# A change to a kernel

A Trainium2 kernel in raw Bass. Each change is traced through the code before it is run; then its result is given, and at the end why.

## The inputs

From the reference program:

~~~python
kernel_name = 'mk_macaron_d2_jaxref_r8_3435a4'
~~~

The reference program's inputs, by name, type and shape:

~~~text
L0_attn_x: float32 [16, 256, 128]
L0_attn_wq: float32 [128, 1024]
L0_attn_wk_down: float32 [128, 64]
L0_attn_wv_down: float32 [128, 64]
L0_attn_wk_up: float32 [32, 128]
L0_attn_wv_up: float32 [32, 128]
L0_attn_wo: float32 [1024, 128]
L0_ffn_router_w: float32 [8, 128]
L0_ffn_expert_fc: float32 [8, 128, 512]
L0_ffn_expert_proj: float32 [8, 128, 512]
L1_attn_Wq: float32 [128, 128]
L1_attn_Wk: float32 [128, 32]
L1_attn_Wv: float32 [128, 32]
L1_attn_Wo: float32 [128, 128]
L1_ffn_router_w: float32 [32, 128]
L1_ffn_router_bias: float32 [32]
L1_ffn_gate_w: float32 [32, 128, 128]
L1_ffn_up_w: float32 [32, 128, 128]
L1_ffn_down_w: float32 [32, 128, 128]
L1_ffn_sgate_w: float32 [512, 128]
L1_ffn_sup_w: float32 [512, 128]
L1_ffn_sdown_w: float32 [128, 512]
~~~

## The kernel

This version passes the check below. Parts that the changes do not touch are left out, as marked.

~~~python
import numpy as np
import concourse.bass as bass
from concourse import mybir
from contextlib import ExitStack
F32, F16, BF16, I32, U32 = (mybir.dt.float32, mybir.dt.float16, mybir.dt.bfloat16, mybir.dt.int32,
                            mybir.dt.uint32)
ALU = mybir.AluOpType
ACT = mybir.ActivationFunctionType
AX = mybir.AxisListType
P = 128
D = 128
TOKENS = 4096
NT = TOKENS // P
GT = 4
NG = NT // GT
# ... lines 16 to 23 left out
        self.tag, self.E, self.K, self.J, self.H, self.parts = tag, E, K, J, H, parts
        self.tiles = NT // parts
        self.ET = E * self.tiles
        self.HC = H // P
        blocks = TOKENS * K // P // parts + E - 1
        self.part_steps = -(-blocks // J)
        self.part_steps += -self.part_steps % 4
        self.part_blocks = self.part_steps * J
        self.steps, self.blocks = self.part_steps * parts, self.part_blocks * parts
        self.YC = 0.5
        self.slot = [g % 4 for g in range(NG)] if K == 1 else [0, 1, 0, 1, 0, 1, 2, 3]
        self.turn = [self.slot[:g].count(u) for g, u in enumerate(self.slot)]
L0 = Moe("top1", E=8, K=1, J=2, H=512, parts=2)
L1 = Moe("top4", E=32, K=4, J=4, H=128, parts=2)
AREA_WORDS = 15360
SC = 4
EARLY = 4
# ... lines 41 to 44 left out
PHASES = ["moe0", "attn0", "moe0", "moe1", "attn1", "moe1"]
class Signal:
    def __init__(self, sem):
        self.sem, self.base = sem, 0
    def at(self, n):
        return self.sem, n + self.base
def stepped(eng, first, last, body, unroll=4):
# ... lines 52 to 59 left out
def wait(eng, signal, n):
    if not is_static(n) or n > 0:
        eng.wait_ge(*signal.at(n))
def build(nc, a, out, phases=None):
    phases = phases or PHASES
    ctx = ExitStack()
    with ctx:
        def sb(name, shape, dt):
            return ctx.enter_context(nc.sbuf_tensor(name, shape, dt))
        def signal(name):
            return Signal(ctx.enter_context(nc.semaphore(name)))
        X = sb("X", [P, NT * D], F32)
# ... lines 72 to 74 left out
        FC = [sb(f"FC{i}", [P, L0.E * 512], F16) for i in range(2)]
        PJ = sb("PJ", [P, L0.E * 512], F32)
# ... lines 77 to 85 left out
        TRI = sb("TRI", [P, P], F16)
        ONES = sb("ONES", [P, P], F16)
# ... lines 88 to 104 left out
        W4 = sb("W4", [P, NT, 4], F32)
        ZERO = sb("ZERO", [P, GT * D], F32)
        AREA = sb("AREA", [P, AREA_WORDS], F32)
        area_at = [0]
        def area(shape, dt, start=None):
            if start is not None:
                area_at[0] = start
            n = int(np.prod(shape))
            words = n if dt == F32 else -(-n // 2)
            v = AREA[:, area_at[0]:area_at[0] + words]
            area_at[0] += words
            assert area_at[0] <= AREA_WORDS
            v = v if dt == F32 else v.bitcast(dt)
            if len(shape) == 2:
                v = v.rearrange("p (a b) -> p a b", b=shape[1])
            if len(shape) == 3:
# ... lines 121 to 129 stand in the diff
        *OH, MH = (route_buffer(F16) for _ in range(5))
        route_own = (LG, EX, CUM, SLOT, PICK, OH, MH)
        LG = area([L0.E * NT], F32, 0)
# ... lines 133 to 138 stand in the diff
        HA = area([1024], F32)
        HF = area([2, 1024], F32)
# ... lines 141 to 146 stand in the diff
                          HF.rearrange("p a b -> p (a b)")]}
        QS = area([3, 2048], F16, 0)
# ... lines 149 to 164 left out
        OTB0 = area([512], F16)
        KS = XNH.rearrange("p (b v k) -> p b v k", v=KV, k=256)
        WST0 = PF[:, :, :].rearrange("p a b -> p (a b)")
# ... lines 168 to 191 stand in the diff
            return PS[:, b:b + n, :].rearrange("p b c -> p (b c)")
        query_rows = nc.dram_tensor("query_rows", [2, 2, P, KV * 256], F16, kind="Internal").ap()
        for L in (L0, L1):
# ... lines 195 to 204 left out
        ln_stat, ln_step = (signal("ln_" + n) for n in ("statistics", "steps"))
        ln_norm, ln_hi = signal("ln_normed"), signal("ln_hi")
        ln_tr = signal("ln_transposed")
        ln_xt = signal("ln_xt_ready")
# ... lines 209 to 214 left out
        sh_gu, sh_silu, sh_h, sh_y, sh_add = (signal(n) for n in (
# ... lines 216 to 218 left out
        bl_tr, bl_xhi, bl_xt, bl_up, bl_act, bl_h, bl_dn, bl_y, bl_st = (signal(n) for n in (
            "block_transposed", "block_x_hi", "block_xt", "block_up", "block_act", "block_hidden", "block_down",
            "block_y", "block_stored"))
        cb_got, cb_add = ([signal(f"combine_gathered{u}") for u in range(4)],
                                    [signal(f"combine_added{u}") for u in range(4)])
        cb_step = signal("combine_steps")
        cb_tile = [signal(f"last_group_gathered{j}") for j in range(GT)]
        cb_tstep = signal("last_group_steps")
# ... lines 227 to 242 left out
            sp.dma_start(BIAS[:, :], a["bias"]).then_inc(bias_loaded.sem, 16)
# ... lines 244 to 280 left out
        def split_vector(dve, first, last):
            for n, (src, hi, lo, m) in list(enumerate(splits))[first:last]:
                dve.wait_ge(*w_hi.at(n + 1))
                nc.vector.scalar_tensor_tensor(out=lo, in0=STG[:, n % 3, :m], scalar=SW, in1=hi,
                                               op0=ALU.mult, op1=ALU.subtract).then_inc(w_lo.sem, 1)
        class Chain:
            def __init__(self, eng, sig, n=0):
                self.eng, self.sig, self.n = eng, sig, n
            def __call__(self, ins):
                self.n += 1
# ... lines 291 to 299 stand in the diff
        def ln_base(k):
            for sig, n in LN_COUNTS.items():
                sig.base = k * n
            logits.base = NG * len([ph for ph in phases[:k] if ph in ("moe0", "moe1")])
        def ln_scales(link, t0, t1):
# ... lines 305 to 327 left out
        def ln_center(dve, g):
            for j in range(GT):
                t = g * GT + j
                ins = nc.vector.tensor_scalar(XN[:, t * D:(t + 1) * D], X[:, t * D:(t + 1) * D],
                                              MEAN[:, t:t + 1], RSTD[:, t:t + 1], ALU.subtract, ALU.mult)
            ins.then_inc(ln_norm.sem, 1)
        def centered(dve, g):
            for j in range(GT):
                t = g * GT + j
                ins = nc.vector.tensor_scalar(XN[:, t * D:(t + 1) * D], X[:, t * D:(t + 1) * D],
                                              MEAN[:, t:t + 1], RSTD[:, t:t + 1], ALU.subtract, ALU.mult)
                if j < GT - 1:
                    yield
            ins.then_inc(ln_norm.sem, 1)
            yield
        def ln_transpose(pe, g, at=0, by=2):
            pe.wait_ge(*ln_norm.at(g + 1))
            wait(pe, ln_xt, g + 1 - by)
            for j in range(GT):
                t = g * GT + j
                ins = nc.tensor.transpose(banks(at + g % by)[:, j * P:(j + 1) * P], XN[:, t * D:(t + 1) * D], IDF[:, :])
            ins.then_inc(ln_tr.sem, 1)
        def ln_half(act, g, at=0, by=2):
            act.wait_ge(*ln_tr.at(g + 1))
            nc.scalar.activation(XT[:, g * 2 * GC:g * 2 * GC + GC], banks(at + g % by), ACT.Copy
                                 ).then_inc(ln_hi.sem, 1)
        def ln_rest(dve, g, at=0, by=2):
            dve.wait_ge(*ln_hi.at(g + 1))
            nc.vector.tensor_tensor(XT[:, g * 2 * GC + GC:(g + 1) * 2 * GC], banks(at + g % by),
                                    XT[:, g * 2 * GC:g * 2 * GC + GC], ALU.subtract).then_inc(ln_xt.sem, 1)
        def ln_logits(pe, L, g, bank=None):
            pe.wait_ge(*ln_xt.at(g + 1))
# ... lines 360 to 366 left out
        def ln_vector(dve, first, link, g0=0):
            if first:
                with dve.Fori(0, NG) as g:
# ... lines 370 to 376 stand in the diff
                if g > g0:
                    ln_rest(dve, g - 1)
            ln_rest(dve, NG - 1)
        def ln_scalar(act, g0=0):
            for g in range(g0, NG):
                ln_half(act, g)
        def ln_tensor(pe, L, g0=0):
            if L:
                pe.wait_ge(*w_lo.at(FIRST if L is L0 else len(splits)))
# ... lines 386 to 392 left out
        def route_tensor(pe, L, parts):
            for q in parts:
                positions(pe, L, q)
                block_row(pe, q)
# ... lines 397 to 403 stand in the diff
        def block_row(pe, q):
            pe.wait_ge(*rt_bex.at(q + 1))
            wait(pe, rt_tab, q)
            nc.tensor.transpose(banks(6)[0:1, 0:P], BEX[:, :], IDF[:, :]).then_inc(rt_brow.sem, 1)
# ... lines 408 to 417 left out
        def block_table(dve, L, q):
            dve.wait_ge(*rt_brow.at(q + 1))
# ... lines 420 to 426 stand in the diff
            lg = LG[:, :ET].rearrange("p (t e) -> p t e", e=E)
            ex = EX[:, :ET].rearrange("p (t e) -> p t e", e=E)
# ... lines 429 to 519 left out
            if L is L1:
                def per_tile(buf):
# ... lines 522 to 528 stand in the diff
                yield from link(nc.vector.tensor_tensor(w4, w4, per_tile(ZSUM), ALU.mult))
                yield from link(nc.vector.reduce_sum(zs, w4, axis=AX.X))
# ... lines 531 to 536 left out
        def route_scalar(act, L, parts):
            if L is L1:
                for q in parts:
# ... lines 540 to 546 stand in the diff
            nc.gpsimd.tensor_tensor(SPARE[0:1, :], HALFNEG[0:1, 0:1], HALFNEG[0:1, 0:1], ALU.add)
        def keep_step(pool, q, chunk, sent_ahead):
            if q == 0 and chunk in (2, 3, 11):
                pool.wait_ge(*ln_xt.at(6))
# ... lines 551 to 556 left out
        def send_rows(L, n):
            t = n // L.K
            return nc.gpsimd.indirect_dma_start(
                out=L.xs[t // L.tiles], out_offset=bass.IndirectOffsetOnAxis(ap=ROWS[L.tag][:, n:n + 1], axis=0),
                in_=XN[:, t * D:(t + 1) * D], in_offset=None).then_inc(dp_sent[t // L.tiles].sem, 16)
        def dispatch_pool(pool, L, sent_ahead):
            pool.wait_ge(*filled[L.tag].at(16 * ZERO_PIECES[L.tag]))
            for n in range(4 * AHEAD if sent_ahead else 0, NT * L.K):
# ... lines 565 to 569 left out
                send_rows(L, n)
# ... lines 571 to 578 stand in the diff
            pe.wait_ge(*w_lo.at(len(splits)))
            pe.wait_ge(*w_down.at(48))
            pe.wait_ge(*rt_step.at(route_steps(L1) // 2 + 1))
            def up(g, j):
                wait(pe, sh_h, g * SC + j - 1)
# ... lines 584 to 587 left out
            def down(g):
                wait(pe, sh_h, g * SC + SC)
                wait(pe, sh_tc, g)
                for j in range(SC):
                    ins = nc.tensor.matmul(banks(4), SD[:, j * D:(j + 1) * D], HS[:, g % 2, j * GC:(j + 1) * GC],
                                           start=j == 0, stop=j == SC - 1)
                ins.then_inc(sh_t.sem, 1)
            def turned(g):
                wait(pe, sh_tc, g + 1)
                wait(pe, sh_add, g)
                for t in range(GT):
                    ins = nc.tensor.transpose(banks(7)[:, t * D:(t + 1) * D], turned_rows[:, t * P:(t + 1) * P],
# ... lines 600 to 606 stand in the diff
                        down(g - 1)
# ... lines 608 to 624 stand in the diff
                    for g in early + late:
                        ln_transpose(pe, g, 5)
# ... lines 627 to 631 left out
        def shared_scalar(act, half, k=None):
            def columns(g):
                wait(act, sh_t, g + 1)
                wait(act, sh_y, g)
                nc.scalar.activation(turned_rows, banks(4), ACT.Copy).then_inc(sh_tc.sem, 1)
# ... lines 637 to 643 stand in the diff
                    nc.scalar.activation(HA[:, (j % 2) * GC:(j % 2 + 1) * GC], banks(j % 2), ACT.Silu,
# ... lines 645 to 656 stand in the diff
                    for g in early + late:
                        ln_half(act, g, 5)
# ... lines 659 to 662 left out
        def shared_add(dve, g):
            dve.wait_ge(*sh_y.at(g + 1))
            x = X[:, bass.ds(g * GC, GC)]
            nc.vector.scalar_tensor_tensor(out=x, in0=banks(7), scalar=L1.YC, in1=x,
                                           op0=ALU.mult, op1=ALU.add).then_inc(sh_add.sem, 1)
        def shared_group_vector(dve, g, between=None):
            for j in range(SC):
# ... lines 670 to 672 left out
                nc.vector.scalar_tensor_tensor(out=HS[:, g % 2, j * GC:(j + 1) * GC], in0=banks(2 + j % 2),
                                               scalar=1.0 / (SX * SW), in1=HA[:, (j % 2) * GC:(j % 2 + 1) * GC],
# ... lines 675 to 681 stand in the diff
            dve.wait_ge(*bias_loaded.at(16))
            dve.wait_ge(*logits.at(NG))
            steps, due = route_part(dve, L1, 1, link, banks(3)[:, :L1.ET], due=SC), [0]
            next(steps)
            def between(n):
                for _ in range(5):
# ... lines 688 to 694 stand in the diff
            assert link.n == route_steps(L1)
        def blocks_sync(sp, L):
            sp.wait_ge(*rt_step.at(route_steps(L)))
            sp.wait_ge(*dp_sent[0].at(16 * L.tiles * L.K))
# ... lines 699 to 760 left out
            def down(s, u, ex):
                for j in range(L.J):
                    for w in down_weights(ex, j):
                        pe.lower_ap(w, for_matmul_weights=False)
                pe.wait_ge(*bl_h.at(s + 1))
                if not (is_static(s) and s < 2):
                    pe.wait_ge(*bl_y.at(s - 1))
                v = u % 2
                for j in range(L.J):
                    for c, w in enumerate(down_weights(ex, j)):
                        hc = (j * L.HC + c) * P
                        ins = nc.tensor.matmul(banks(6 + v)[:, j * D:(j + 1) * D], HF[:, v, hc:hc + P], w,
                                               start=c == 0, stop=c == L.HC - 1)
                ins.then_inc(bl_dn.sem, 1)
# ... lines 775 to 828 left out
            def down(s, u):
                ex = experts(u)
                weights = [WD[:, bass.ds(ex[j], D)] for j in range(L.J)]
                for w in weights:
                    pe.lower_ap(w, for_matmul_weights=False)
                pe.wait_ge(*bl_h.at(s + 1))
                if not (is_static(s) and s < 2):
                    pe.wait_ge(*bl_y.at(s - 1))
                for j, w in enumerate(weights):
                    ins = nc.tensor.matmul(banks(6 + u % 2)[:, j * D:(j + 1) * D],
                                           activations(u)[:, j * P:(j + 1) * P], w, start=True, stop=True)
                ins.then_inc(bl_dn.sem, 1)
# ... lines 841 to 955 left out
        def blocks_vector(dve, L, last):
# ... lines 957 to 961 left out
            def step(s, u):
# ... lines 963 to 971 left out
                nc.vector.scalar_tensor_tensor(out=HF[:, v, :HCOL], in0=banks(2 + 2 * v, 2), scalar=1.0 / (SX * SW),
                                               in1=HA[:, :HCOL], op0=ALU.mult, op1=ALU.mult).then_inc(bl_h.sem, 1)
# ... lines 974 to 976 left out
            if L.parts == 2:
                for s in range(L.part_steps, L.steps):
                    step(s, s % 4)
                    n = s - L.part_steps
                    if L is L1 and n % 6 > 1 and n > 6:
                        combine_rounds(dve, L, n // 6 - 1, last, [n % 6 - 2])
                    if L is L0 and n % 2 == 1 and n > 3:
# ... lines 984 to 1001 stand in the diff
                        out=slots[L.tag][u][:, c * D:(c + 1) * D], out_offset=None, in_=L.ys[g * GT // L.tiles],
                        in_offset=bass.IndirectOffsetOnAxis(ap=ROWS[L.tag][:, g * GK + c:g * GK + c + 1], axis=0)
                    ).then_inc(got.sem, 16)
                    if L is L0 and c == 3 and g < NG // 2:
                        pool.wait_ge(*got.at(16 * (L.turn[g] * GK + c + 1)))
        def combine_rounds(dve, L, g, last, rounds):
            u, GK = L.slot[g], GT * L.K
            if 0 in rounds:
                dve.wait_ge(*cb_got[u].at((L.turn[g] + 1) * (16 * GK)))
                dve.wait_ge(*sh_add.at(g + 1))
# ... lines 1012 to 1071 left out
        def combine_vector(dve, L, k, link, nxt):
            last = not k
# ... lines 1074 to 1078 left out
            if L is L0:
                for g in range(0, NG, 2):
# ... lines 1081 to 1093 left out
                    if nxt == "moe1" and g + 2 == NG // 2:
                        dve.wait_ge(*bl_dn.at(L0.steps))
                        ahead(L0, 1)
                        route_vector(dve, L1, [0])
                        ahead(L0, -1)
# ... lines 1099 to 1104 stand in the diff
                    for n in early:
                        ln_center(dve, n)
# ... lines 1107 to 1136 left out
        def combine_tensor(pe, k, L, nxt):
            ln_base(k)
            for g in range(0, NG, 2):
# ... lines 1140 to 1146 left out
                if nxt == "moe1" and g + 2 == NG // 2:
                    pe.wait_ge(*bl_y.at(L0.steps))
# ... lines 1149 to 1151 left out
        bl_st = [bl_st, signal("block_stored1")]
        (b_w, b_cst, b_whi, b_wlo, b_pstep, b_proj, b_rope, b_v, b_pack, b_ktr, b_kt, b_q1tr, b_q1,
         b_m, b_q2tr, b_q2, b_oc, b_vt, b_on, b_otr, b_ot, b_y, b_oadd, b_nstep, b_rstep, b_s, b_max, b_st,
         b_exp, b_pv) = (signal("attn1_" + n) for n in (
             "weights", "constants", "weights_hi", "weights_lo", "pack_steps", "projected", "rotated",
             "v_copied", "packed", "k_transposed", "k_copied", "q_transposed", "q_copied", "max_written",
# ... lines 1158 to 1164 stand in the diff
             "weights", "constants", "weight_products", "weights_hi", "weights_lo", "k_products", "k_hi", "k_lo",
# ... lines 1166 to 1536 left out
        def tile_turns(eng, turn):
            for c in range(-5, NT + 3):
# ... lines 1539 to 1550 stand in the diff
            yield 18
            ln_rest(dve, 0, 7, 1)
# ... lines 1553 to 1559 stand in the diff
            yield
            yield from centered(dve, 3)
            yield 21
            ln_rest(dve, 3, 7, 1)
            yield 22
            dve.wait_ge(*bias_loaded.at(16))
# ... lines 1566 to 1572 stand in the diff
            if c == SCORED:
                pe.wait_ge(*b_on.at(c - 1))
                for g in range(NG // 2):
                    ln_logits(pe, L1, g, 7)
# ... lines 1577 to 1589 stand in the diff
                pe.wait_ge(*rt_step.at(1))
            if c == TOTALS:
# ... lines 1592 to 1598 stand in the diff
                route_exp(act, 0, g - 2)
        def attn1_sync(sp):
            for dst, name in ((WST, "aqkv"), (AOF, "awo"),
# ... lines 1602 to 1608 stand in the diff
            nc.gpsimd.memset(LNSP, LOGSP).then_inc(b_cst.sem, 1)
            nc.gpsimd.memset(V32, 0.0).then_inc(b_cst.sem, 1)
            pool.wait_ge(*b_cst.at(7))
# ... lines 1612 to 1617 stand in the diff
                wait(pool, b_ktr, t)
# ... lines 1619 to 1621 left out
                nc.gpsimd.tensor_copy(KP[:, :, :, 16:24], k8).then_inc(b_pstep.sem, 1)
                wait(pool, b_pstep, 2 * t + 1)
                nc.gpsimd.tensor_tensor(KP[:, :, :, 8:16], k8, KP[:, :, :, 0:8], ALU.subtract
                                        ).then_inc(b_pack_k.sem, 1)
            def pack_q(i, c):
# ... lines 1627 to 1632 left out
                nc.gpsimd.tensor_copy(qp[:, :, 8:16], q8).then_inc(b_pstep.sem, 1)
                wait(pool, b_pstep, 2 * t + 2)
                nc.gpsimd.tensor_tensor(qp[:, :, 16:24], q8, qp[:, :, 0:8], ALU.subtract).then_inc(b_pack.sem, 1)
            def turn(i, c):
# ... lines 1637 to 1643 stand in the diff
                    attn1_step(pool, n // 4)
                send_rows(L1, n)
        def attn1_step(pool, chunk):
            if chunk < 9:
                pool.wait_ge(*b_exp.at(min(4 * (NT - 5) + 5 * chunk // 2, 4 * NT)))
            else:
                pool.wait_ge(*b_oadd.at(NT + chunk - 10))
# ... lines 1651 to 1658 stand in the diff
                wait(pe, b_kt, (i * 4 + c // 2) * 2 + 2)
# ... lines 1660 to 1678 left out
            def values(i, c, n):
# ... lines 1680 to 1682 left out
                wait(pe, b_oc, t)
# ... lines 1684 to 1690 stand in the diff
                t = i * 8 + c
# ... lines 1692 to 1704 left out
            def q_four(c, sig):
# ... lines 1706 to 1708 left out
                ins.then_inc(sig.sem, 1)
            def turn(i, c):
                t = i * 8 + c
                for g in range(4):
# ... lines 1713 to 1718 left out
# ... lines 1719 to 1725 stand in the diff
                        wait(pe, b_q2, t + 1)
                        q_four(c + 1, b_q2tr)
                    if g == 0 and tile_exists(i, c - 3):
                        wait(pe, b_on, t - 2)
                        wait(pe, b_rope, t + 5 if tile_exists(i, c + 4) else NT)
# ... lines 1731 to 1734 left out
                    if g == 1 and tile_exists(i, c + 4):
                        wait(pe, b_pack_k, t + 5)
# ... lines 1737 to 1740 left out
                        for n in range(2):
                            ins = nc.tensor.transpose(bank1[:, n * P:(n + 1) * P],
                                                      KP[:, 2 * n:2 * n + 2, :, :].rearrange("p g r c -> p (g r c)"),
# ... lines 1744 to 1750 stand in the diff
# ... lines 1751 to 1753 left out
                    if g == 2 and tile_exists(i, c + 3):
# ... lines 1755 to 1759 left out
# ... lines 1760 to 1766 stand in the diff
            def exp(i, c, g):
                n = 4 * (i * 8 + c) + g
# ... lines 1769 to 1775 stand in the diff
                wait(act, b_pv, 4 * t + 4)
                wait(act, b_vt, t)
                nc.scalar.activation(OS, banks(6), ACT.Copy).then_inc(b_oc.sem, 1)
            def turn(i, c):
                t = i * 8 + c
# ... lines 1781 to 1787 stand in the diff
# ... lines 1788 to 1802 left out
                    if g == 3 and tile_exists(i, c + 3):
                        wait(act, b_q1tr, t + 4)
                        wait(act, b_s, 4 * t + 8)
                        nc.scalar.activation(QT1[:, (c + 3) % 2, :], bank1[:, 0:512], ACT.Copy
# ... lines 1807 to 1814 stand in the diff
                    if due[0] > c:
                        return
                    due[0] = max(due[0], next(ahead_steps, NT + 9) or 0)
            dve.wait_ge(*b_whi.at(1))
            nc.vector.scalar_tensor_tensor(out=AW[1], in0=WST, scalar=SW, in1=AW[0], op0=ALU.mult,
                                           op1=ALU.subtract).then_inc(b_wlo.sem, 1)
            dve.wait_ge(*b_cst.at(9))
# ... lines 1822 to 1842 left out
            def turn(i, c):
# ... lines 1844 to 1849 left out
                for g in range(4):
# ... lines 1851 to 1860 left out
                    if g == 1 and tile_exists(i, c - 3):
                        wait(dve, b_y, t - 2)
                        x = X[:, bass.ds((t - 3) * D, D)]
                        nc.vector.scalar_tensor_tensor(out=x, in0=banks(0)[:, 352:480], scalar=1.0 / SX, in1=x,
                                                       op0=ALU.mult, op1=ALU.add).then_inc(b_oadd.sem, 1)
                    if g == 2 and tile_exists(i, c - 2):
# ... lines 1867 to 1878 stand in the diff
        ATTN1_COUNTS.update({s: 4 * NT for s in (b_s, b_max, b_st, b_exp, b_pv)})
# ... lines 1880 to 1895 left out
        def counts(ph):
            c = {}
            if ph in ("moe0", "moe1"):
                c.update(moe_counts(L0 if ph == "moe0" else L1))
            if ph == "attn0":
                c.update(ATTN0_COUNTS)
            if ph == "attn1":
                c.update(ATTN1_COUNTS)
            return c
# ... lines 1905 to 1910 left out
        def each_phase(run):
            for s in every:
                s.base = 0
# ... lines 1914 to 1922 stand in the diff
                        ready = None
                if ph == "attn0":
                    ready = [(a_add.sem, a_add.base)]
                if ph == "attn1":
                    ready = [(b_oadd.sem, b_oadd.base)]
# ... lines 1928 to 1930 left out
        def _(sp):
            setup_sync(sp)
            def run(ph, ready, n, nxt):
# ... lines 1934 to 1937 left out
                if nxt == "attn0":
                    attn0_weights_sync(sp)
# ... lines 1940 to 1946 stand in the diff
        @block.gpsimd
        def _(pool):
            setup_pool(pool)
            def run(ph, ready, n, nxt):
# ... lines 1951 to 1957 stand in the diff
# ... lines 1958 to 1960 left out
        def _(act):
# ... lines 1962 to 2113 left out
~~~

## The check

Each version is built for the chip and then run in the instruction-level simulator with its race detector on. The run must end, and the outputs must be finite and agree with the reference within bounds. A version can fail by a data race, a semaphore race, a deadlock, NaN or inf, wrong values, a read of memory that it has not written, or a refusal by the build. The simulator fills memory that was never written with NaN and refuses most reads of bytes that still belong to an earlier tile. The race detector takes semaphore waits and drains, with what follows from them, as order. Queue order serves between TensorE's matmuls and transposes, except in the row-tile case below; on another engine it does not order a compute instruction's write after an earlier compute instruction's read, whatever the distance. It also counts as data races, when nothing orders them, two engines on one PSUM bank and 32-partition quadrant, reads included; two matmuls from different row tiles of one tiling mode into one bank and quadrant; and two Pool instructions in which different Q7 cores both read or both write the same 16 partitions, the cores being counted from each operand's start partition. A wait on an engine's compute instruction covers its earlier compute instructions. Most reads of SBUF or PSUM bytes last written under another tensor's name are refused, padding included.

## Change 1, to the kernel above

~~~diff
--- before.py
+++ after.py
@@ -121,9 +121,9 @@
                 v = v.rearrange("p (a b c) -> p a b c", b=shape[1], c=shape[2])
             return v
         route_at = [0]
-        def route_buffer(dt):
+        def route_buffer(dt, home=PJ):
             words = L1.ET if dt == F32 else L1.ET // 2
-            v = PJ[:, route_at[0]:route_at[0] + words]
+            v = home[:, route_at[0]:route_at[0] + words]
             route_at[0] += words
             return v if dt == F32 else v.bitcast(dt)
         LG, EX, CUM, SLOT, PICK = (route_buffer(F32) for _ in range(5))
@@ -133,6 +133,9 @@
         EX, CUM, SLOT, PICK = (area([L0.ET], F32) for _ in range(4))
         *OH, MH = (area([L0.ET], F16) for _ in range(5))
         ROUTE = {L0.tag: (LG, EX, CUM, SLOT, PICK, OH, MH), L1.tag: route_own}
+        beside_attn1 = [False]
+        def route_buffers(L):
+            return ROUTE_LATE if L is L1 and beside_attn1[0] else ROUTE[L.tag]
         XG = area([4, 4 * D], F32, 0)
         XTF = area([2, 4 * P], F32)
         XTB = XTF.rearrange("p a b -> p (a b)").bitcast(F16).rearrange("p (a b) -> p a b", a=2)
@@ -141,6 +144,10 @@
         HS = area([2, SC * GC], F32)
         YS = area([2, 4 * D], F32)
         YG = area([2 * GT * 4 * D], F32)
+        route_at[0] = 0
+        LG, EX, CUM, SLOT, PICK = (route_buffer(F32, YG) for _ in range(5))
+        *OH, MH = (route_buffer(F16, YG) for _ in range(5))
+        ROUTE_LATE = (LG, EX, CUM, SLOT, PICK, OH, MH)
         turned_rows = XTF[:, 0, :]
         slots = {"top1": [YG[:, u * GT * D:(u + 1) * GT * D] for u in range(4)],
                  "top4": [YG[:, :GT * 4 * D], YG[:, GT * 4 * D:], XG.rearrange("p a b -> p (a b)"),
@@ -168,24 +175,29 @@
         WQT, WOH, WKS, WVS, WUK, WUV = (WST0[:, c:c + n] for c, n in (
             (0, 1024), (1024, 1024), (2048, 192), (2240, 64), (2304, 32), (2336, 512)))
         MASKF = PB0[0][:, :, :].rearrange("p a b -> p (a b)")[:, 0:1024].bitcast(F32)
-        AW = [area([352], F16, 0), area([352], F16)]
+        QP = [area([16, 32], F16, 2048 if n == 0 else None) for n in range(4)]
+        KT = area([4, 2, 2 * P], F16)
+        assert area_at[0] <= 4096
+        V32 = area([8, 4, 32], F32, 6144)
+        KP = area([4, 2, 32], F16)
+        LNSP = area([1], F32)
+        AW = [area([352], F16), area([352], F16)]
         AOF = area([D], F32)
         COS, SIN = (area([2, 160], F32) for _ in range(2))
-        LNSP = area([1], F32)
         RT = area([2, 160], F32)
         RF = area([2, 160], F32)
-        QP = [area([16, 32], F16) for _ in range(4)]
-        KP = area([4, 2, 32], F16)
-        KT = area([4, 2, 2 * P], F16)
-        V32 = area([8, 4, 32], F32)
         QT1, QT2 = (area([2, 512], F16) for _ in range(2))
         MX = area([2, 16], F32)
-        PF1 = [area([4, 1024], F32) for _ in range(2)]
-        OS = area([4 * P], F32)
+        assert area_at[0] <= 10240
+        OS = area([4 * P], F32, 10240)
         ON = area([16, 8], F32)
         RC = area([16], F32)
         OT = area([P], F32)
-        WST = PF1[0][:, 0, 0:352]
+        assert area_at[0] <= 11264
+        WST = FC[0][:, :].bitcast(F32)[:, 0:352]
+        def exponentials(c, g):
+            home = PJ[:, g * 1024:(g + 1) * 1024]
+            return home if c % 2 else FC[g // 2][:, :].bitcast(F32)[:, g % 2 * 1024:(g % 2 + 1) * 1024]
         STG = area([3, 2048], F32, 7680)
         PS = ctx.enter_context(nc.psum_tensor("PS", [P, 8, 512], F32))
         def banks(b, n=1):
@@ -291,9 +303,9 @@
                 ins.then_inc(self.sig.sem, 1)
                 yield
                 self.eng.wait_ge(*self.sig.at(self.n))
-        def statistics(tile):
+        def statistics(tile, sig=None):
             return nc.vector.bn_stats(STAT[:, bass.ds(tile, 1), :].rearrange("p a b -> p (a b)"),
-                                      X[:, bass.ds(tile * D, D)]).then_inc(ln_stat.sem, 1)
+                                      X[:, bass.ds(tile * D, D)]).then_inc((sig or ln_stat).sem, 1)
         def ahead(L, sign):
             for sig in (rt_step, rt_choice, rt_pos, rt_bex, rt_brow, rt_tab, rt_row):
                 sig.base += sign * moe_counts(L)[sig]
@@ -370,7 +382,7 @@
                     for j in range(GT):
                         statistics(g * GT + j)
             dve.wait_ge(*consts.at(CONSTS))
-            dve.wait_ge(*ln_stat.at(NT))
+            dve.wait_ge(*(b_stat.at(0) if g0 else ln_stat.at(NT)))
             scaled(link, g0 * GT, NT)
             for g in range(g0, NG):
                 ln_center(dve, g)
@@ -397,7 +409,7 @@
         def positions(pe, L, q):
             pe.wait_ge(*rt_choice.at(q + 1))
             wait(pe, rt_row, q)
-            MH, n = ROUTE[L.tag][-1], L.ET
+            MH, n = route_buffers(L)[-1], L.ET
             nc.tensor.matmul(banks(5)[:, :n], TRI[:, :], MH[:, :n], start=True, stop=True)
             nc.tensor.matmul(banks(6)[:, :n], ONES[:, :], MH[:, :n], start=True, stop=True
                              ).then_inc(rt_pos.sem, 1)
@@ -420,7 +432,7 @@
             nc.vector.tensor_copy(BTAB[0:1, q * L.part_blocks:(q + 1) * L.part_blocks],
                                   banks(6)[0:1, 0:L.part_blocks]).then_inc(rt_tab.sem, 1)
         def route_part(dve, L, q, link, got, beside=None, due=None):
-            LG, EX, CUM, SLOT, PICK, OH, MH = ROUTE[L.tag]
+            LG, EX, CUM, SLOT, PICK, OH, MH = route_buffers(L)
             E, K, ET, TQ = L.E, L.K, L.ET, L.tiles
             T0 = q * TQ
             tq = slice(T0, T0 + TQ)
@@ -522,7 +534,7 @@
                     return buf[:, tq].unsqueeze(2).to_broadcast([P, TQ, 4])
                 w4, zs = W4[:, tq, :], ZSUM[:, tq]
                 if due:
-                    yield NG * SC
+                    yield 2 * NG * SC
                 dve.wait_ge(*rt_exp.at(2 * q + 2))
                 yield from link(nc.vector.reduce_sum(zs, ex, axis=AX.X))
                 yield from link(nc.vector.reciprocal(zs, zs))
@@ -540,7 +552,7 @@
                     for n in range(2):
                         route_exp(act, q, n)
         def route_exp(act, q, n):
-            v = W4[:, q * L1.tiles:(q + 1) * L1.tiles, :] if n else ROUTE[L1.tag][1]
+            v = W4[:, q * L1.tiles:(q + 1) * L1.tiles, :] if n else route_buffers(L1)[1]
             act.wait_ge(*rt_shift.at(2 * q + n + 1))
             nc.scalar.activation(v, v, ACT.Exp).then_inc(rt_exp.sem, 1)
         def carry_wait():
@@ -571,8 +583,12 @@
                 if L is L0 and q == 1 and n % 4 == 3:
                     pool.wait_ge(*dp_sent[q].at(16 * (n % (L.tiles * L.K) + 1)))
         def shared_groups(half, group):
-            for g in range(half * NG // 2, (half + 1) * NG // 2):
+            for g in range(NG // 2, NG) if half else range(early_groups()):
                 group(g)
+        def early_groups():
+            return NG // 2 if beside_attn1[0] else NG
+        def starts(g):
+            return g == 0 or g == early_groups()
         TAIL = [([0], []), ([1], [2]), ([3], [4]), ([5], [])]
         TAIL_END = [6, 7]
         def shared_tensor(pe, half, k=None):
@@ -600,7 +616,7 @@
                                               IDF[:, :])
                 ins.then_inc(sh_y.sem, 1)
             def group(g):
-                later = g % (NG // 2) != 0
+                later = not starts(g)
                 for j in range(SC):
                     up(g, j)
                     if j == 1 and later:
@@ -608,17 +624,21 @@
                 if later:
                     turned(g - 1)
             if half == 0:
-                for g in range(NG // 2):
+                for g in range(early_groups()):
                     group(g)
                     if g == 0:
                         positions(pe, L1, 1)
-                block_row(pe, 1)
-                down(NG // 2 - 1)
-                turned(NG // 2 - 1)
+                    if g == NG // 2 - 1:
+                        block_row(pe, 1)
+                down(early_groups() - 1)
+                turned(early_groups() - 1)
                 return
             pe.wait_ge(*bl_y.at(L1.steps))
             if k:
                 ln_base(k)
+                for g in range(NG // 2):
+                    ln_transpose(pe, g, 5)
+                return
             for i, (early, late) in enumerate(TAIL):
                 group(NG // 2 + i)
                 if k:
@@ -637,7 +657,7 @@
             def group(g):
                 for j in range(SC):
                     n = g * SC + j
-                    if j == 3 and g % (NG // 2) != 0:
+                    if j == 3 and not starts(g):
                         columns(g - 1)
                     act.wait_ge(*sh_gu.at(n + 1))
                     wait(act, sh_h, n - 1)
@@ -645,12 +665,15 @@
                                          scale=1.0 / (SX * SW)).then_inc(sh_silu.sem, 1)
             if half == 0:
                 shared_groups(0, group)
-                columns(NG // 2 - 1)
+                columns(early_groups() - 1)
                 route_scalar(act, L1, [1])
                 return
             act.wait_ge(*bl_h.at(L1.steps))
             if k:
                 ln_base(k)
+                for g in range(NG // 2):
+                    ln_half(act, g, 5)
+                return
             for i, (early, late) in enumerate(TAIL):
                 group(NG // 2 + i)
                 if k:
@@ -675,7 +698,7 @@
                                                op0=ALU.mult, op1=ALU.mult).then_inc(sh_h.sem, 1)
                 if between:
                     between(n + 1)
-            if g % (NG // 2) != 0:
+            if not starts(g):
                 shared_add(dve, g - 1)
         def shared_vector(dve):
             link = Chain(dve, rt_step, route_steps(L1) // 2)
@@ -688,7 +711,7 @@
                     if due[0] <= n:
                         due[0] = max(due[0], next(steps) or 0)
             shared_groups(0, lambda g: shared_group_vector(dve, g, between))
-            shared_add(dve, NG // 2 - 1)
+            shared_add(dve, early_groups() - 1)
             for _ in steps:
                 pass
             block_table(dve, L1, 1)
@@ -984,18 +1007,20 @@
                         combine_group(dve, L, (n - 5) // 2, last)
                 if L is L1:
                     combine_group(dve, L, NG // 2 - 1, last)
-        def combine_pool(pool, L):
+        def combine_pool(pool, L, first, last):
             GK = GT * L.K
-            for g in range(NG):
-                if g * GT % L.tiles == 0:
-                    for u in range(2):
-                        pool.wait_ge(*bl_st[u].at(8 * L.part_steps * (g * GT // L.tiles + 1)))
+            for n in range(first, last):
+                g, c = divmod(n, GK)
+                if c == 0:
+                    if g * GT % L.tiles == 0:
+                        for u in range(2):
+                            pool.wait_ge(*bl_st[u].at(8 * L.part_steps * (g * GT // L.tiles + 1)))
+                    wait(pool, cb_add[L.slot[g]], L.turn[g])
                 u = L.slot[g]
-                wait(pool, cb_add[u], L.turn[g])
-                for c in range(GK):
+                if L is L1 or L is L0:
                     if L is L1 and g < NG // 2 and c % 4 == 0 and 4 * g + c // 4 > 2:
                         pool.wait_ge(*bl_h.at(L.part_steps + 3 * (4 * g + c // 4 - 2) // 2))
-                    if L is L1 and g > max(EARLY, NG // 2) and c == 0:
+                    if L is L1 and first == 0 and g > NG // 2 and c == 0:
                         pool.wait_ge(*sh_h.at(SC * g))
                     got = cb_tile[c // L.K] if L is L1 and g == NG - 1 else cb_got[u]
                     nc.gpsimd.indirect_dma_start(
@@ -1099,6 +1124,12 @@
                 return
             if k:
                 scales(0, NT // 2)
+                for g in range(NG // 2):
+                    ln_center(dve, g)
+                    if g > 0:
+                        ln_rest(dve, g - 1, 5)
+                ln_rest(dve, NG // 2 - 1, 5)
+                return
             for i, (early, late) in enumerate(TAIL):
                 g = NG // 2 + i
                 if k:
@@ -1158,7 +1189,7 @@
              "q_max_transposed", "q_max_copied", "values_copied", "values_turned", "values_normed",
              "values_transposed", "values_t_copied", "output", "added", "norm_steps", "rotation_steps",
              "scores_by_query", "max", "scores_by_key", "exp", "values"))
-        b_pack_k = signal("attn1_k_packed")
+        b_pack_k, b_stat = signal("attn1_k_packed"), signal("attn1_statistics")
         (a_w, a_cst, a_prod, a_whi, a_wlo, a_k, a_khi, a_klo, a_v, a_vhi, a_vlo, a_q, a_qhi, a_qlo, a_s, a_max,
          a_s0, a_max0, a_mt, a_mc, a_st, a_ex, a_phi, a_plo, a_pv, a_rc, a_on, a_ohi, a_olo, a_ot, a_oc,
          a_out, a_add) = (signal("attn0_" + n) for n in (
@@ -1539,12 +1570,54 @@
                 turn(0, c)
         AHEAD = 11
         SLOT_STEPS = (4, 4, 4, 4)
-        TURNED = {17: 0, 18: 1, 19: 2, 20: 3}
+        ADDED = {4: -1, 5: 3, 6: 7, 7: 11}
+        TURNED = {4: 4, 7: 5, 11: 6, 14: 7, 17: 0, 18: 1, 19: 2, 20: 3}
+        NEXT_LAYER = 16
         SCORED, TOTALS, POSITIONS, STEPS_TO_TOTALS = 21, 23, 24, 8
-        def route_ahead(dve, ln_link):
+        def group_added(dve, g):
+            L, u, GK = L1, L1.slot[g], GT * L1.K
+            y = slots[L.tag][u]
+            dve.wait_ge(*sh_add.at(g + 1))
+            if g < NG - 1:
+                dve.wait_ge(*cb_got[u].at((L.turn[g] + 1) * (16 * GK)))
+            for k in range(L.K):
+                for j in range(GT):
+                    if g == NG - 1 and k == 0:
+                        dve.wait_ge(*cb_tile[j].at(16 * L.K))
+                    if k > 0 and j == 0:
+                        dve.wait_ge(*(cb_step.at(g * 3 + k) if g < NG - 1 else cb_tstep.at(k * GT)))
+                    t, c = g * GT + j, j * L.K + k
+                    x = X[:, t * D:(t + 1) * D]
+                    ins = nc.vector.scalar_tensor_tensor(out=x, in0=y[:, c * D:(c + 1) * D],
+                                                         scalar=W4[:, t, k:k + 1], in1=x,
+                                                         op0=ALU.mult, op1=ALU.add)
+                    if g == NG - 1 and k < L.K - 1:
+                        ins.then_inc(cb_tstep.sem, 1)
+                    if j < GT - 1:
+                        yield
+                if k == L.K - 1:
+                    ins.then_inc(cb_add[u].sem, 1)
+                elif g < NG - 1:
+                    ins.then_inc(cb_step.sem, 1)
+                yield
+            dve.wait_ge(*cb_add[u].at(L.turn[g] + 1))
+            for j in range(GT):
+                statistics(g * GT + j)
+                yield
+        def route_ahead(dve, ln_link, k):
+            for g in range(NG // 2, NG):
+                yield ADDED[g]
+                yield from group_added(dve, g)
+                dve.wait_ge(*ln_stat.at((g + 1) * GT))
+                yield from ln_scales(ln_link, g * GT, (g + 1) * GT)
+                yield from centered(dve, g)
+                yield [c for c in TURNED if TURNED[c] == g][0] + 1
+                ln_rest(dve, g, 7, 1)
+                yield
+            ln_base(k)
             rt_link = Chain(dve, rt_step)
             yield 15
-            dve.wait_ge(*ln_stat.at(12))
+            dve.wait_ge(*b_stat.at(12))
             yield from ln_scales(ln_link, 0, 12)
             for g in range(3):
                 yield from centered(dve, g)
@@ -1553,7 +1626,7 @@
             yield 19
             ln_rest(dve, 1, 7, 1)
             yield
-            dve.wait_ge(*ln_stat.at(16))
+            dve.wait_ge(*b_stat.at(16))
             yield from ln_scales(ln_link, 12, 16)
             yield 20
             ln_rest(dve, 2, 7, 1)
@@ -1566,7 +1639,8 @@
             dve.wait_ge(*logits.at(NG // 2))
             yield from route_part(dve, L1, 0, rt_link, banks(7), (TOTALS + 1, POSITIONS + 1))
             assert rt_link.n == route_steps(L1) // 2
-        def route_ahead_tensor(pe, c):
+        def route_ahead_tensor(pe, c, k):
+            ln_base(k if c >= NEXT_LAYER else k - 1)
             if c in TURNED:
                 pe.wait_ge(*b_on.at(c - 1))
                 ln_transpose(pe, TURNED[c], 7, 1)
@@ -1577,13 +1651,14 @@
             if c == TOTALS:
                 pe.wait_ge(*b_on.at(c - 1))
                 pe.wait_ge(*rt_choice.at(1))
-                nc.tensor.matmul(banks(7), ONES[:, :], ROUTE[L1.tag][-1], start=True, stop=True
+                nc.tensor.matmul(banks(7), ONES[:, :], route_buffers(L1)[-1], start=True, stop=True
                                  ).then_inc(rt_tot.sem, 1)
             if c == POSITIONS:
                 pe.wait_ge(*b_on.at(c - 1))
-                nc.tensor.matmul(banks(7), TRI[:, :], ROUTE[L1.tag][-1], start=True, stop=True
+                nc.tensor.matmul(banks(7), TRI[:, :], route_buffers(L1)[-1], start=True, stop=True
                                  ).then_inc(rt_pos.sem, 1)
-        def route_ahead_read(pe, c):
+        def route_ahead_read(pe, c, k):
+            ln_base(k if c >= NEXT_LAYER else k - 1)
             if c in TURNED:
                 pe.wait_ge(*ln_xt.at(TURNED[c] + 1))
             if c == SCORED:
@@ -1592,7 +1667,8 @@
                 pe.wait_ge(*rt_step.at(STEPS_TO_TOTALS))
             if c == POSITIONS:
                 pe.wait_ge(*rt_read.at(1))
-        def route_ahead_scalar(act, c, g):
+        def route_ahead_scalar(act, c, g, k):
+            ln_base(k if c > NEXT_LAYER else k - 1)
             if c - 1 in TURNED and g == 0:
                 ln_half(act, TURNED[c - 1], 7, 1)
             if c == TOTALS + 1 and g > 1:
@@ -1602,7 +1678,9 @@
                               (COS[:, :, :], "acos"), (SIN[:, :, :], "asin")):
                 sp.dma_start(dst, a[name]).then_inc(b_w.sem, 16)
         def attn1_pool(pool):
-            pool.wait_ge(*ln_norm.at(NG))
+            pool.wait_ge(*ln_norm.at(NG // 2))
+            for u in range(2):
+                pool.wait_ge(*bl_st[u].at(8 * L1.steps))
             for q in QP:
                 nc.gpsimd.memset(q[:, :, :], 0.0).then_inc(b_cst.sem, 1)
             nc.gpsimd.memset(KP[:, :, :, :], 0.0).then_inc(b_cst.sem, 1)
@@ -1612,6 +1690,12 @@
             nc.gpsimd.memset(KP[:, :, :, 24], MSCALE).then_inc(b_cst.sem, 1)
             nc.gpsimd.memset(V32[:, :, :, 8], 1.0).then_inc(b_cst.sem, 1)
             pool.wait_ge(*b_cst.at(9))
+            gathered = [NT * L1.K // 2]
+            def gathers(n):
+                upto = min(gathered[0] + n, NT * L1.K)
+                combine_pool(pool, L1, gathered[0], upto)
+                gathered[0] = upto
+            gathers(8)
             def pack_k(i, c):
                 t = i * 8 + c
                 wait(pool, b_rope, t + 1)
@@ -1637,7 +1721,9 @@
                 if tile_exists(i, c + 4):
                     pack_k(i, c + 4)
                     pack_q(i, c + 4)
+                    gathers(4)
             tile_turns(pool, turn)
+            assert gathered[0] == NT * L1.K
             pool.wait_ge(*rt_row.at(1))
             for n in range(4 * AHEAD):
                 if n % 4 == 0:
@@ -1651,8 +1737,7 @@
         def attn1_tensor(pe, k):
             pe.wait_ge(*b_wlo.at(1))
             pe.wait_ge(*b_cst.at(9))
-            pe.wait_ge(*ln_xt.at(NG))
-            ln_base(k)
+            pe.wait_ge(*ln_xt.at(NG // 2))
             def scores(i, c, g):
                 t = i * 8 + c
                 wait(pe, b_q1, t + 1)
@@ -1684,7 +1769,7 @@
                 for g in range(4):
                     at = odd * 512 + k * 256
                     ins = nc.tensor.matmul(banks(6)[32 * g:32 * (g + 1), odd * 256:(odd + 1) * 256],
-                                           V32[:, (c // 2 * 2 + k) % 8, g, :], PF1[c % 2][:, g, at:at + 256],
+                                           V32[:, (c // 2 * 2 + k) % 8, g, :], exponentials(c, g)[:, at:at + 256],
                                            start=k == 0, stop=k == 1)
                 ins.then_inc(b_pv.sem, 1)
             def values_turned(i, c):
@@ -1719,7 +1804,7 @@
                     if g == 3 and tile_exists(i, c - 1):
                         values(i, c - 1, 3)
                     if g == 3:
-                        route_ahead_tensor(pe, c)
+                        route_ahead_tensor(pe, c, k)
                     if g == 0 and tile_exists(i, c + 1):
                         wait(pe, b_m, t + 2)
                         wait(pe, b_q1, t + 3 if tile_exists(i, c + 2) else NT)
@@ -1744,7 +1829,7 @@
                                                       IDH[:, :])
                         ins.then_inc(b_ktr.sem, 1)
                     if g == 1 and tile_exists(i, c - 2):
-                        route_ahead_read(pe, c - 1)
+                        route_ahead_read(pe, c - 1, k)
                         values_turned(i, c - 2)
                     if g == 1 and tile_exists(i, c - 3):
                         wait(pe, b_ot, t - 2)
@@ -1760,7 +1845,8 @@
                         q_four(c + 3, b_q1tr)
             tile_turns(pe, turn)
         def attn1_scalar(act, k):
-            ln_base(k)
+            for u in range(2):
+                act.wait_ge(*bl_st[u].at(8 * L1.steps))
             act.wait_ge(*b_w.at(64))
             nc.scalar.activation(AW[0], WST, ACT.Copy, scale=SW).then_inc(b_whi.sem, 1)
             act.wait_ge(*b_cst.at(9))
@@ -1769,7 +1855,7 @@
                 wait(act, b_st, n + 1)
                 if tile_exists(i, c - 2):
                     wait(act, b_pv, 4 * (i * 8 + c) - 4)
-                nc.scalar.activation(PF1[c % 2][:, g, :], banks(4, 2), ACT.Exp, bias=LNSP[:, 0:1],
+                nc.scalar.activation(exponentials(c, g), banks(4, 2), ACT.Exp, bias=LNSP[:, 0:1],
                                      scale=SCALE1).then_inc(b_exp.sem, 1)
             def values_copy(i, c):
                 t = i * 8 + c
@@ -1781,7 +1867,7 @@
                 for g in range(4):
                     if tile_exists(i, c):
                         exp(i, c, g)
-                    route_ahead_scalar(act, c, g)
+                    route_ahead_scalar(act, c, g, k)
                     if g == 0 and tile_exists(i, c - 2):
                         values_copy(i, c - 2)
                     if g == 0 and tile_exists(i, c - 3):
@@ -1807,8 +1893,7 @@
                                              ).then_inc(b_q1.sem, 1)
             tile_turns(act, turn)
         def attn1_vector(dve, last, k, ln_link):
-            ln_base(k)
-            ahead_steps, due = route_ahead(dve, ln_link), [NT]
+            ahead_steps, due = route_ahead(dve, ln_link, k), [NT]
             due[0] = next(ahead_steps)
             def between(c, n):
                 for _ in range(n):
@@ -1867,12 +1952,12 @@
                         norm(i, c - 2)
                     if g == 3 and not last and tile_exists(i, c - 3):
                         wait(dve, b_oadd, t - 2)
-                        statistics(t - 3)
+                        statistics(t - 3, b_stat)
                     if g == 3 and tile_exists(i, c + 5):
                         rope(i, c + 5)
             tile_turns(dve, turn)
             assert next(ahead_steps, NT) == NT
-        ATTN1_COUNTS = {b_w: 64, b_cst: 9, b_whi: 1, b_wlo: 1, b_pack_k: NT, b_pstep: 2 * NT}
+        ATTN1_COUNTS = {b_w: 64, b_cst: 9, b_whi: 1, b_wlo: 1, b_pack_k: NT, b_pstep: 2 * NT, b_stat: NT}
         ATTN1_COUNTS.update({s: NT for s in (b_proj, b_rope, b_v, b_pack, b_ktr, b_kt, b_q1tr, b_q1, b_m,
                                              b_q2tr, b_q2, b_on, b_otr, b_ot, b_y, b_oadd, b_nstep, b_rstep)})
         ATTN1_COUNTS.update({s: NT for s in (b_oc, b_vt)})
@@ -1914,9 +1999,16 @@
             ready = [(x_loaded.sem, 16)]
             for n, ph in enumerate(phases):
                 ln_base(n)
+                beside_attn1[0] = "attn1" in phases[:n + 1]
                 run(ph, ready, n, phases[n + 1] if n + 1 < len(phases) else None)
+                nxt = phases[n + 1] if n + 1 < len(phases) else None
+                held = (*cb_got, *cb_add, *cb_tile, cb_step, cb_tstep, sh_add, *bl_st)
                 for s, c in counts(ph).items():
-                    s.base += c
+                    if nxt != "attn1" or s not in held:
+                        s.base += c
+                if ph == "attn1":
+                    for s, c in counts("moe1").items():
+                        s.base += c if s in held else 0
                 if ph in ("moe0", "moe1"):
                     ready = [(cb_add[u].sem, cb_add[u].base) for u in range(4)]
                     if n + 1 < len(phases):
@@ -1940,7 +2032,7 @@
                 if ph == "attn0":
                     attn0_sync(sp)
                 if ph == "attn1":
-                    sp.wait_ge(*ln_norm.at(NG))
+                    sp.wait_ge(*ln_norm.at(NG // 2))
                     attn1_sync(sp)
             each_phase(run)
             sp.wait_ge(*written.at(16 * NG))
@@ -1951,7 +2043,7 @@
                 if ph in ("moe0", "moe1"):
                     L = L0 if ph == "moe0" else L1
                     dispatch_pool(pool, L, first_group(n))
-                    combine_pool(pool, L)
+                    combine_pool(pool, L, 0, NT * L.K // 2 if nxt == "attn1" else NT * L.K)
                 if ph == "attn0":
                     attn0_pool(pool)
                 if ph == "attn1":
~~~

### Trace

1. Hunks in order.
- `route_buffer` gains `home=PJ`. `ROUTE_LATE` is carved from YG, and `route_buffers(L)` picks it when `beside_attn1[0]`.
- The attn1 area is re-laid at words 2048, 6144 and 10240. PF1 becomes `exponentials` over FC[0], FC[1] and PJ; WST moves to FC[0].
- `statistics` takes a signal. `ln_vector` waits on `b_stat.at(0)` when g0. The late-routing yield doubles.
- `early_groups`/`starts`: the shared expert runs 8 groups in half 0 before attn1, 4 after it.
- Half 1 with k only normalizes groups 0..3 (banks 5, 6).
- `combine_pool` takes a range.
- `group_added` and the extended `route_ahead` run inside attn1 (bank 7, cb_*, ln_*).
- ln_base switches at c=16. Pool, SP and ACT start waits change, and `gathers` is added.
- Base bookkeeping gains `held`; call sites change.

2. Area layout, GC taken as 512. XG 0–2048, XTF 2048–3072, HA –4096, HF –6144, HS –10240, YS –11264, YG –15360; the sum is exactly AREA_WORDS. New attn1: QP 4×256 words 2048–3072, KT 1024 words –4096, so that assert holds with equality. V32 6144–7168, KP –7296, LNSP –7297, AW –7649, AOF –7777, COS/SIN –8417, RT/RF –9057, QT1/QT2 –10081, MX –10113, below 10240. OS 10240–10752, ON –10880, RC –10896, OT –11024, below 11264. Slots 0 and 1 are YG, slot 2 is XG (0–2048), and slot 3 is the HF entry (4096–6144). No pending gather slot overlaps an attn1 buffer.

3. ROUTE_LATE: 5×512 + 5×256 = 3840 words in YG's 4096. Does it collide with y rows of groups 4 and 5 (slots 0, 1)? Route writes begin near turn 22. `group_added(5)` ends with `dve.wait_ge(*cb_add[u].at(L.turn[g] + 1))`, earlier on the same queue, and it had waited on `cb_got`. Both the DMA writes and the DVE reads are ordered before the route writes.

In the last moe1, gathers into YG wait on `bl_st`. The block loads feeding it wait on `rt_step.at(route_steps(L))`, so every routing step is over by then.

4. Exponentials: c even uses FC[g//2] as 2048 fp32 words, with columns `g % 2 * 1024`; c odd uses PJ columns g*1024, up to 4096. Sizes fit. The old PJ content is route_own. Its readers finish before blocks start, and ACT now waits on `bl_st[u].at(8 * L1.steps)`. WST shares FC[0] with exp(0,0). DVE's WST read increments b_wlo, PE waits on it before scores, and ACT waits on b_st: ordered. Whether FC holds something layer 1 needs is in omitted lines. Its size is L0.E*512, and no printed L1 line reads it.

5. YS versus OS/ON/OT: the block stores read YS. ACT waits on both bl_st totals before writing OS. DVE's ON and RC, and ACT's OT, depend on values derived from OS, so they follow transitively. QP overlays XTF and turned_rows; Pool waits on ln_norm.at(4) plus bl_st. SP waits only on ln_norm.at(4), but writes FC[0] and 7649–8417 (old HS). DVE reached ln_norm after `shared_add(7)` and all block steps, so the HS readers are done.

6. Shared half 0 before attn1: groups 0..7, `starts` true only at 0 (8 is never reached). PE's down(7), turned(7) close it; ACT's `columns(7)` and DVE's `shared_add(7)` match. `block_row` after group 3 waits on rt_bex.at(2). DVE must produce it by between(16), since its next step needs sh_gu of group 4. The old code also needed it before turned(3), after the same between(16), so no new cycle appears. Bank 6 then holds the block row through groups 4..7, which use banks 0–4 and 7. `yield 2 * NG * SC` is 64 while n reaches 32, so the rt_exp wait stays after the groups, where ACT issues `route_scalar`.

After attn1 the flag gives 4, and starts at 0 and 4 as before.

7. HS reuse at group 4, formerly drained: down(2) is issued within PE group 3, before up(4,0), so the sh_gu wait orders DVE's write to HS[0].

8. Half 1 with k: DVE centers g and rests g-1. PE transposes into 5+g%2 after bl_y, ACT copies, DVE rests. Group 2's transpose waits on ln_xt 1, and DVE issues rest(0) after center(1): no cycle. PE attn1 waits on ln_xt.at(4), freeing banks 5 and 6.

9. Pool gathers: first call in moe1 is n 0..63; in attn1 gathers(8), then 4 per turn from c=-4. Group 4 is complete at turn -3, group 5 (32) at turn 1, group 6 (48) at turn 5, and group 7 (64) at turn 9. DVE begins them at turns -1, 5 (after rest(4)), 8 and 12. Each need is later than its supply. cb_add waits: slots 0 and 1 need turn 2, already reached by groups 2 and 3; slots 2 and 3 need 0 and are skipped. The range ends at 128, so the assert holds.

10. Semaphore values. g=4: cb_got[0] at 3·256, its last use in this layer. cb_step: groups 0..3 give 12, then k=0 makes 13 = `g * 3 + k` for k=1. Group 7: k=0 gives cb_tstep 4 = `k * GT`. These need old bases during attn1. `held` keeps cb_*, sh_add and bl_st unadvanced when nxt is attn1, and adds moe1's counts afterwards. `ready` reads cb_add.base before that, but a next phase exists and the hunk's tail sets `ready = None`.

11. LN bases. each_phase sets ln_base(4), taken as k-1 for attn1. PE at c=14 and its read at c-1=14 use k-1; c=17 uses k. ACT c=15 uses k-1, c=18 uses k. DVE calls `ln_base(k)` after rest(7). ln_stat gets 16 from moe1 and 16 from group_added, so `ln_stat.at((g + 1) * GT)` is met with 20..32. The next layer's statistics go to b_stat, so the two streams cannot fill each other's counts. `b_stat.at(0)` reads the base after attn1's count of NT, if ln_vector is built in the following phase. The at(12) wait at turn 15 needs tile 11, written at turn 14.

12. Deadlock test of DVE pace: does centering precede PE's transpose? A group costs 16 adds, 4 statistics, the scale chain, 4 centers and a few yields. With 16 steps a turn, the existing 19-to-20 schedule fits one scale chain in a turn. So a group is about 40 steps: turns 5–7, 8–11 and 12–14 hold 48, 64 and 48. The tightest, groups 5 and 7, center within turns 7 and 14 before PE's g==3. The exact chain length is omitted.

13. Bank 7: each transpose waits on `b_on.at(c - 1)`, and values_turned at c+1 waits on ln_xt through route_ahead_read. DVE's rest is due at c+1, before b_on. XT of group 4 is ready at turn 5, group 5 at 8, 6 at 12, 7 at 15; tiles 16, 20, 24 and 28 are used about five turns ahead, at 11, 15, 19 and 23. All are later.

14. ROWS and W4: group_added uses W4 tiles 16..31, and the new route part 0 writes 0..15. ROWS columns 64..127 are read by gathers, and new rows go to 0..63. XN second half is rewritten after cb_got, which follows bl_st and dispatch.

15. Weighing: no fault follows from printed lines. The riskiest new access is the reuse of YG for routing after slots 0 and 1, closed by the cb_got and cb_add waits in `group_added`. Residual risks are FC's use in layer 1 and the step pace. The forecast is a pass.

Verdict before the run: it passes the check (chance of passing: 79 in 100).

### Result

The version passed the check.

## Why change 1 passed

A near version deadlocked:

~~~text
DeadlockException: Deadlock detected!
simulate(): machine quiescent with 9 timeline(s) still parked — deadlock:
  Core 0: DVE waits for PE, PE waits for PL, PL waits for DVE.
  The program has branches, so an instruction said to be still to come may never run.
  Core 0: DVE is stuck at I-9331 (TensorReduce, kernel.py:1938): attn1_scores_by_query (Sem194) is 6 and must be >= 7. PE I-30321 (Matmult, kernel.py:1749) would add 1, but comes 7 instructions after I-30312, where PE is stuck; 121 more instructions would add to it.
[cut]
~~~

From that version to this one:

~~~diff
--- before.py
+++ after.py
@@ -1021,5 +1021,5 @@
                     if L is L1 and g < NG // 2 and c % 4 == 0 and 4 * g + c // 4 > 2:
                         pool.wait_ge(*bl_h.at(L.part_steps + 3 * (4 * g + c // 4 - 2) // 2))
-                    if L is L1 and g > NG // 2 and c == 0 and early_groups() < NG:
+                    if L is L1 and first == 0 and g > NG // 2 and c == 0:
                         pool.wait_ge(*sh_h.at(SC * g))
                     got = cb_tile[c // L.K] if L is L1 and g == NG - 1 else cb_got[u]
~~~

The easiest place to break is `combine_pool`, which now also runs inside attn1. There it gathers groups 4 to 7 while Pool must also pack keys and queries.

The near version guarded the `sh_h.at(SC * g)` wait with `early_groups() < NG`. In attn1 `early_groups()` is 4, so group 5 waits for `sh_h.at(20)`. `sh_h` is not in `held`, so its base has likely already moved past moe1's count (`moe_counts` is left out). Only the next moe1 could reach that value.

Pool has gathered 64 to 71 at first, 72 to 75 in turn -4 and 76 to 79 in turn -3. It stops at n = 80 in turn -2, with tiles 0 to 2 packed. PE then likely stops at `wait(pe, b_pack_k, t + 5)` in turn -1, value 4. DVE is parked on the scores, at 6 of 7. That is the message's ring DVE, PE, PL, DVE, although it does not print Pool's own wait.

The passing line tests `first == 0`. The attn1 calls start at 64 or later, so they skip the wait. The moe1 before attn1 ends at n = 63, group 3. In the last moe1 the wait still holds back groups 5 to 7, against that phase's own counts. The deciding rule is in the code: a wait must name an increment that does not itself depend on what the waiter issues only after that wait. What a chip does was not run.

The trace in hindsight. The forecast was right, but its reasons miss the riskiest wait. Step 9 counts the gathers correctly (group 4 complete in turn -3, group 5 in turn 1), yet checks only `cb_add` among the waits inside `combine_pool`. It never tests `sh_h.at(SC * g)` or its `first == 0` guard. Step 10 lists what `held` keeps without asking about `sh_h`, which it omits. Step 15 ranks the YG reuse first, not this wait.

Step 12 rested on an omitted chain length and an assumed 16 steps a turn, and step 4 left FC's use in layer 1 open. The pass settles both for the simulator.

To carry over. When a helper containing semaphore waits is split so that part of it runs in a later phase, check each wait's base and producer at every call site, and that its guard excludes the calls whose producer runs only after the waiting engine.
